# A change to a kernel

A Trainium2 kernel in raw Bass. Each change is traced through the code before it is run; then its result is given, and at the end why.

## The inputs

From the reference program:

~~~python
kernel_name = 'mk_decoder_preln_d1_seqx_r8_d90bc3'
~~~

The reference program's inputs, by name, type and shape:

~~~text
x: float32 [64, 64, 128]
ctx_1024: float32 [64, 64, 128]
L0_attn_W_DQ: float32 [128, 32]
L0_attn_b_DQ: float32 [32]
L0_attn_W_UQ: float32 [32, 1024]
L0_attn_b_UQ: float32 [1024]
L0_attn_W_DKV: float32 [128, 32]
L0_attn_b_DKV: float32 [32]
L0_attn_W_UK: float32 [32, 1024]
L0_attn_b_UK: float32 [1024]
L0_attn_W_UV: float32 [32, 1024]
L0_attn_b_UV: float32 [1024]
L0_attn_W_QR: float32 [32, 256]
L0_attn_b_QR: float32 [256]
L0_attn_W_KR: float32 [128, 32]
L0_attn_b_KR: float32 [32]
L0_attn_W_O: float32 [1024, 128]
L0_attn_b_O: float32 [128]
L0_xattn_Wg: float32 [128, 8]
L0_xattn_bg: float32 [8]
L0_xattn_W1: float32 [8, 128, 512]
L0_xattn_b1: float32 [8, 512]
L0_xattn_W2: float32 [8, 512, 128]
L0_xattn_b2: float32 [8, 128]
L0_ffn_gate_w: float32 [32, 128]
L0_ffn_gate_bias: float32 [32]
L0_ffn_w_gate: float32 [32, 64, 128]
L0_ffn_w_up: float32 [32, 64, 128]
L0_ffn_w_down: float32 [32, 128, 64]
L0_ffn_sh_gate: float32 [128, 128]
L0_ffn_sh_up: float32 [128, 128]
L0_ffn_sh_down: float32 [128, 128]
~~~

## The kernel

This version passes the check below. Parts that the changes do not touch are left out, as marked.

~~~python
import math
from contextlib import ExitStack
import concourse.bass as bass
from concourse import mybir
F32 = mybir.dt.float32
F32R = mybir.dt.float32r
U32 = mybir.dt.uint32
I32 = mybir.dt.int32
ALU = mybir.AluOpType
ACT = mybir.ActivationFunctionType
AX = mybir.AxisListType
ds = bass.ds
P = 128
T, D = 4096, 128
NT = T // P
ST = 512
NS = T // ST
TPS = ST // P
S = 64
SPT = P // S
H, DK, DC, DR = 8, 128, 32, 32
QR = DC + 1
KV = DC + DR
HP = H // 2
KR = S + QR
# ... lines 26 to 28 left out
NBK = (2 * T + E1 * (ST - 1)) // ST
NCB = NBK * FB
E2, I2 = 32, 64
NP2 = E2 // 2
NC2 = NP2 + 1
GR, GE, TOPG = 8, 4, 4
NG = NC2 // 4 * 3 + 1
NP = 6
FB2 = (0, 1, 4, 5)
# ... lines 38 to 52 stand in the diff
SM_SCALE = 1.0 / math.sqrt(DK + DR)
HUGE = 1e30
LAG1, NB1, RB1, WB, XB, BB = 4, 6, 4, 3, 3, 6
LAG2, RB2, CB2, TB2 = 3, 4, 10, 6
BEHIND, EARLY = 5, 5
SC = 4
BG = 2
NBG = NP2 // BG
SLOTS = dict(cmbA=-5, cmbB=-4, paggr=-3, prstd=-2, pnb=-1, pxn=0, pxT_ps=2, pxT=2, fxl=3, lg=4, lgS=4, back=5, sc=6, rt_a=7,
             rt_b=8, rt_c=9, rt_d=10, c_ps=14, cT=14, accS=8, tp=10, x2=12)
FIRST = dict(cmbB=4, paggr=4, pnb=5, pxn=7, pxT_ps=9, pxT=9, fxl=10, lg=12, lgS=12, back=13, sc=13, rt_a=13, rt_b=14, rt_c=15,
             rt_d=16, c_ps=18, cT=18)
def steps_at(i, p):
    steps = [(name, 1) for name, s in FIRST.items() if divmod(s, NC2) == (i, p)]
    return steps + [(name, j) for name, s in SLOTS.items() if name not in ("accS", "tp", "x2")
                    for j in [i + 1 if s >= 0 else i + 2] if s % NC2 == p and 2 <= j < NS]
def weighted_at():
    steps, done = {}, 0
    for n in range(NS * NC2):
        left = NS * NC2 - 1 - n
        last = max(1, done, n + 1 - min(BEHIND, left))
        steps[n], done = range(done, last), last
    assert done == NS * NC2
# ... lines 76 to 87 left out
def decoder_kernel(nc, x, ctx_in, W_DQ, b_DQ, W_UQ, b_UQ, W_DKV, b_DKV, W_UK, b_UK, W_UV, b_UV, W_QR, b_QR,
# ... lines 89 to 97 left out
    xs = nc.dram_tensor("x_sorted", (NBK * ST, D), F32, kind="Internal").ap()
# ... lines 99 to 101 left out
    with ExitStack() as stack:
# ... lines 103 to 105 left out
        bank = [stack.enter_context(nc.psum_tensor(f"bank{i}", [P, 512], F32)) for i in range(4)]
# ... lines 107 to 110 left out
        x_all = sb("x_all", [P, NT, D])
# ... lines 112 to 115 left out
        before = sb("before", [P, GR, GR])
# ... lines 117 to 128 left out
        with ExitStack() as outer:
# ... lines 130 to 133 left out
            obz, obb = (sb(n, [P, D]) for n in ("obz", "obb"))
# ... lines 135 to 137 left out
            bkv = sb("bkv", [2 * KV, 1])
# ... lines 139 to 162 left out
            wo_a = a("wo_a", [P, H, D])
# ... lines 164 to 177 left out
            xn = a("xn", [P, 2, TPS, D])
            xnh, xnl = (a(n, [P, ST], F32R) for n in ("xnh", "xnl"))
            cq = a("cq", [KR, 2, ST])
            kvS = a("kvS", [2 * KV, 2, ST], F32R)
            ckvD = a("ckvD", [DC, 2, TPS * SPT, 2, S])
            kst = a("kst", [KR, 2, HP, ST])
            smax, ssum, rden = (a(n, [P, NP, H, 1]) for n in ("smax", "ssum", "rden"))
            sm = a("sm", [P, NP, H * S])
            ph = a("ph", [P, H * S])
# ... lines 187 to 192 left out
        with ExitStack() as st:
# ... lines 194 to 196 left out
            xh, xl = (a(n, [P, 2, ST], F32R) for n in ("xh", "xl"))
# ... lines 198 to 233 left out
        s_rope, s_bias, s_wo = (sem(n) for n in ("rope_in", "head_biases_in", "wo_in"))
        s_xin = [sem(f"x_in{i}") for i in range(3)]
# ... lines 236 to 250 left out
        s_shift, s_exp1 = sem("router1_shifted"), sem("router1_exp")
        s_picked, s_rank, s_pos, s_eb = (
            sem(n) for n in ("router1_picked", "router1_ranks", "router1_positions", "block_experts"))
        s_rows, s_rowsS = sem("rows_spread"), sem("rows_read")
        s_hps, s_hqk, s_hv = (sem(n) for n in ("heads_transposed", "hq_and_hk", "hv"))
        s_gps, s_G, s_ops, s_N = (sem(n) for n in ("absorbed", "absorbed_read", "out_products", "out_products_read"))
# ... lines 257 to 263 stand in the diff
        F = {n: sem("f2_" + n) for n in (
            "up gate act rc t dn accS tp x2 cmb1 cmb bst pstat prstd pnb pxn pxT_ps fxh xT fxl lg lgS back sc cw c_ps cT "
            "chain").split()}
        s_cs = sem("c_rows_out")
        s_bc = [sem(f"c_broadcast{g}") for g in range(4)]
        s_out = sem("out_done")
# ... lines 270 to 286 left out
        def _(sp):
            def load_x(part):
                t = (slice(0, 8), slice(8, 16), slice(16, NT))[part]
                sp.dma_start(x_all[:, t, :], x_v[:, t, :]).then_inc(s_xin[part], 16)
            def load_ctx(i):
                sp.dma_start(ctxb[:, i, :, :], ctx_v[:, i * TPS:(i + 1) * TPS, :]).then_inc(s_ctx[i // 2], 16)
            for dst, w in ((wq_a, W_UQ), (wk_a, W_UK), (wv_a, W_UV)):
                sp.dma_start(dst[0:DC, :, :], w.rearrange("c (h k) -> c h k", h=H)).then_inc(s_heads, 16)
            load_x(0)
            sp.dma_start(wqr_a[0:DC, :, :], W_QR.rearrange("c (h r) -> c h r", h=H)).then_inc(s_rope, 16)
            sp.dma_start(wqr_a[DC:QR, :, :], b_QR.rearrange("(o h r) -> o h r", o=1, h=H)).then_inc(s_rope, 16)
# ... lines 298 to 311 stand in the diff
                         wraw[:, WB - 1, 0, :].unsqueeze(1).to_broadcast([P, NBK, F1])).then_inc(s_zero, 16)
            sp.wait_ge(s_eb, 1)
            def load_raw(g):
                if g == NG - 1:
                    for n, sh in enumerate((sh_gate, sh_up, sh_down)):
                        sp.dma_start(f2_raw(g)[:, n, :], sh).then_inc(s_late, 16)
# ... lines 318 to 323 left out
                sp.dma_start(dst, src).then_inc(s_late, 16)
            def load_expert(b):
                if b == WB - 1:
                    sp.wait_ge(s_zero, 16)
                if b >= WB:
                    sp.wait_ge(B["w1l"], b - WB + 1)
                    sp.wait_ge(B["w2l"], b - WB + 1)
                if b >= BB:
                    sp.wait_ge(B["yT"], b - BB + 1)
                e = sp.value_load(ebi[0:1, b:b + 1], min_val=0, max_val=E1 - 1)
                sp.dma_start(wraw[:, b % WB, 0, :].unsqueeze(1),
# ... lines 335 to 337 left out
                sp.dma_start(bcur[:, b % BB, :].unsqueeze(1), bT[:, ds(e, 1), :]).then_inc(s_w[b % WB], 16)
            def load_sorted(b):
                if b >= XB:
                    sp.wait_ge(B["xT_ps"], b - XB + 1)
                sp.dma_start(xg[:, b % XB, :, :], xs_v[b]).then_inc(s_xg[b % XB], 16)
            def store_sorted(b):
                sp.wait_ge(B["ysb"], b + 1)
                sp.dma_start(ys_v[b], ysb[:, b % 2, :, :]).then_inc(s_y[b % 2], 16)
            for b in range(WB):
                load_expert(b)
            for i in range(SC):
                sp.wait_ge(s_sc[i], NT // SC * 32)
# ... lines 350 to 362 left out
            def store_out(i):
                sp.wait_ge(F["x2"], i + 1)
                sp.dma_start(out_v[:, i * TPS:(i + 1) * TPS, :], x_all[:, i * TPS:(i + 1) * TPS, :]).then_inc(s_out, 16)
            def spread_c(j):
                sp.wait_ge(F["cT"], j + 1)
                for t in range(TPS):
                    sp.dma_start(cs[j][:, t * P:(t + 1) * P], cT[t * E2:(t + 1) * E2, :]).then_inc(s_cs, 16)
                sp.wait_ge(s_cs, 16 * TPS * (j + 1))
                rows = cs[j].rearrange("(k q) t -> q k t", q=2)
                for g in range(NBG):
                    at = slice(g * BG, (g + 1) * BG)
                    if j >= 1:
                        sp.wait_ge(F["t"], (j - 1) * NC2 + g * BG + 12)
                    before_it = j * NBG // 4 + g // 4
                    if before_it >= 1:
                        sp.wait_ge(s_bc[g % 4], 32 * before_it)
                    for q in range(2):
                        sp.dma_start(bcb[q * I2:(q + 1) * I2, at, :],
                                     rows[q:q + 1, at, :].to_broadcast([I2, BG, ST])).then_inc(s_bc[g % 4], 16)
# ... lines 382 to 388 left out
            sp.wait_ge(s_out, 16 * NS)
        @block.gpsimd
        def _(pool):
# ... lines 392 to 409 left out
            def rstd1(part):
                pool.wait_ge(s_stat, part + 1)
                t = slice(*PARTS[part])
                pool.tensor_tensor(mv1[:, t, 1], mv1[:, t, 1], mhalf[:, t], ALU.pow).then_inc(s_pow, 1)
# ... lines 414 to 437 left out
            def normalise_p(n):
                pool.wait_ge(A["rden"], n + 1)
                at = sm[:, n % NP, :].rearrange("p (h t) -> p h t", h=H)
                pool.tensor_tensor(at, at, rden[:, n % NP, :, :].to_broadcast([P, H, S]), ALU.mult)\
                    .then_inc(A["p"], 1)
            def rstd_pair(m):
                pool.wait_ge(A["eps"], m // 2 + 1)
                at = mva[:, (m - 1) % 8:(m - 1) % 8 + 2, 1]
                pool.tensor_tensor(at, at, mhalf[:, 0:2], ALU.pow).then_inc(A["rstd"], 1)
            def scatter(m):
                pool.wait_ge(A["xs"], m + 1)
# ... lines 449 to 451 left out
                for c in range(2):
                    pool.indirect_dma_start(out=xs, out_offset=bass.IndirectOffsetOnAxis(ap=posi[:, m, c:c + 1], axis=0),
                                            in_=xsb[:, m % SC, :], in_offset=None).then_inc(s_sc[m % SC], 16)
            def router1_positions():
                pool.wait_ge(s_cnt, 1)
                pool.wait_ge(s_base, 1)
                ch.done(pool.tensor_tensor(pa[:, :, :], pa[:, :, :], nbase[:, :].unsqueeze(2).to_broadcast([P, E1, NT]),
                                           ALU.add))
                for c, chosen in enumerate((pick, pick2)):
                    ch.done(pool.tensor_tensor(chosen[:, :, :], pa[:, :, :].rearrange("p e t -> p t e"),
                                               chosen[:, :, :], ALU.mult))
                    ch.done(pool.tensor_tensor(fold[:, :, :], chosen[:, :, 0:4], chosen[:, :, 4:8], ALU.add))
# ... lines 464 to 481 stand in the diff
            def w_high(b, part):
                if part == 0:
                    pool.wait_ge(s_w[b % WB], 48 * (b // WB + 1))
                if part == 0 and b >= 2:
                    pool.wait_ge(B["up"], FB * (b - 1))
                if part == 1 and b >= 2:
                    pool.wait_ge(B["dn"], FB * (b - 1))
                pool.tensor_scalar((W1h, W2h)[part][:, b % 2, :], wraw[:, b % WB, part, :], 1.0, 0.0, ALU.mult,
                                   ALU.add).then_inc(B[("w1h", "w2h")[part]], 1)
# ... lines 491 to 518 left out
            def rstd(j):
                pool.wait_ge(F["pstat"], j + 1)
                pool.tensor_tensor(mvp[:, :, 1], mvp[:, :, 1], meps[:, :], ALU.add).then_inc(F["prstd"], 1)
# ... lines 522 to 538 left out
        def _(act):
            def copy(dst, src):
                return act.activation(dst, src, ACT.Copy)
            for dst, b in ((wq_a, b_UQ), (wk_a, b_UK), (wv_a, b_UV)):
                act.dma_start(dst[DC:QR, :, :], b.rearrange("(o h k) -> o h k", o=1, h=H)).then_inc(s_heads, 16)
# ... lines 544 to 573 left out
            def out_absorbed():
                act.wait_ge(s_ops, 1)
                copy(Nov[:, :, :], bank[5][:, 0:2 * D].rearrange("p (k d) -> p k d", k=2))
                copy(obz[:, :], bank[5][:, 2 * D:3 * D]).then_inc(s_N, 1)
            def out_bias():
                act.wait_ge(s_ops, 2)
                copy(obb[:, :], bank[0][:, 3 * D:4 * D]).then_inc(s_N, 1)
            def normalise1(m, t):
                if m >= 2 and t == 0:
                    act.wait_ge(A["xT"], m - 1)
                at = m * TPS + t
                for part, (first, _) in enumerate(PARTS):
                    if at == first:
                        act.wait_ge(s_rstd1, part + 1)
                ins = act.activation(xn[:, m % 2, t, :], x_all[:, at, :], ACT.Identity, bias=nm1[:, at:at + 1],
                                     scale=mv1[:, at, 1:2])
                if t == TPS - 1:
                    ins.then_inc(A["xn"], 1)
            def head(name, m, part):
                q = m % 2
                if name == "xn":
                    normalise1(m, part)
                if name == "xh":
                    act.wait_ge(A["xT"], m + 1)
                    if m >= 1:
                        act.wait_ge(A["cq_ps"], m)
                    copy(xnh[:, :], bank[1][:, :]).then_inc(A["xh"], 1)
                if name == "kvS":
# ... lines 602 to 608 stand in the diff
                if name == "cqS":
                    act.wait_ge(A["cq_ps"], m + 1)
                    if m >= 2:
                        act.wait_ge(A["s_ps"], (m - 1) * TPS)
                    act.activation(cq[:, q, :], bank[3][0:KR, :], ACT.Identity, bias=bq[:, :]).then_inc(A["cq"], 1)
                if name == "kst":
                    act.wait_ge(A["k_ps"], m * HP + part + 1)
                    if m >= 2 and part == 0:
                        act.wait_ge(A["s_ps"], (m - 1) * TPS)
                    act.activation(kst[:, q, part, :], bank[2 + part % 2][0:KR, :], ACT.Identity,
                                   bias=kb[0:KR, part:part + 1]).then_inc(A["kst"], 1)
                if name == "vh":
                    act.wait_ge(A["v_ps"], m + 1)
                    if m == 0:
                        act.wait_ge(s_vzero, 1)
                    if m >= 2:
                        act.wait_ge(A["u_ps"], (m - 1) * TPS)
                    vp = bank[1][:, 0:TPS * SPT * DC].rearrange("p (b c) -> p b c", c=DC)
                    for j in range(2):
                        at = slice(j * S, (j + 1) * S)
                        ins = copy(vf[at, q, :, j, :], vp[at, :, :])
                    ins.then_inc(A["vh"], 1)
            def exponent(n):
                act.wait_ge(A["sm"], n + 1)
                at = sm[:, n % NP, :]
                act.activation(at, at, ACT.Exp, scale=SM_SCALE).then_inc(A["exp"], 1)
            def transposed_p(n):
                act.wait_ge(A["pT_ps"], n + 1)
                if n >= 1:
                    act.wait_ge(A["u_ps"], n)
                copy(ph[:, :], bank[6][:, :]).then_inc(A["ph"], 1)
# ... lines 640 to 647 left out
                for step in head_steps(n, ("vh", "kst", "kvS", "cqS", "xh", "xn")):
# ... lines 649 to 666 left out
            def sorted_high(b):
# ... lines 668 to 670 left out
                copy(xh[:, b % 2, :], bank[6][:, :]).then_inc(B["xh"], 1)
# ... lines 672 to 708 left out
            def prep_x(j):
                act.wait_ge(F["pxT_ps"], j + 1)
                copy(fxh[:, (j % 2) * ST:(j % 2 + 1) * ST], bank[7][:, :]).then_inc(F["fxh"], 1)
                copy(xTt[:, :], bank[7][:, :]).then_inc(F["xT"], 1)
# ... lines 713 to 767 left out
        def _(dve):
            tt, ts = dve.tensor_tensor, dve.tensor_scalar
# ... lines 770 to 775 left out
            def statistics(first, last):
                for t in range(first, last):
                    ins = dve.bn_stats(st6[:, t, :], x_all[:, t, :])
                ch.done(ins)
                for t in range(first, last):
                    ins = dve.bn_aggr(mv1[:, t, :], st6[:, t, :])
                ch.done(ins)
            def variance_eps(part):
                t = slice(*PARTS[part])
                ts(mv1[:, t, 1], mv1[:, t, 1], EPS, None, ALU.add).then_inc(s_stat, 1)
            def negated_mean1(part):
                dve.wait_ge(s_pow, part + 1)
                t = slice(*PARTS[part])
                dve.scalar_tensor_tensor(nm1[:, t], mv1[:, t, 0], -1.0, mv1[:, t, 1], ALU.mult, ALU.mult)\
                    .then_inc(s_rstd1, 1)
            dve.wait_ge(s_hps, 2)
            heads_k = bank[4][:, 0:H * QR].rearrange("p (h c) -> p h c", h=H)
            dve.tensor_copy(hk[:, :, :], heads_k[:, :, 0:DC])
            dve.tensor_copy(hkb[:, :, :], heads_k[:, :, DC:QR]).then_inc(s_hqk, 1)
            dve.wait_ge(s_xin[0], 16)
            statistics(0, 4)
            variance_eps(0)
            statistics(4, 8)
            negated_mean1(0)
            variance_eps(1)
            negated_mean1(1)
            dve.wait_ge(s_xin[1], 16)
            statistics(8, 16)
            variance_eps(2)
            def keys_low():
                dve.wait_ge(s_G, 1)
                tt(GB[0:KV, :, :, :].rearrange("p k j c -> p j k c"),
                   bank[3][0:KV, :].rearrange("p (j k c) -> p j k c", j=2, k=HP),
                   GA[0:KV, :, :, :].rearrange("p k j c -> p j k c").bitcast(F32), ALU.subtract).then_inc(s_gb, 1)
            def out_bias():
                dve.wait_ge(s_small, N_SMALL)
# ... lines 812 to 826 stand in the diff
                    dve.wait_ge(s_lg1, q - 1)
                dve.tensor_copy(cxT[:, q % 2, :, :], pair_banks[:, :, :]).then_inc(s_cxT, 1)
            rev_b = rev[:, :].unsqueeze(1).to_broadcast([P, NT, E1])
            def reach_top(dst, values, top):
                ch.done(dve.tensor_reduce(top[:, :, :], values, AX.X, ALU.max))
                ch.done(tt(dst[:, :, :], values, top[:, :, :].to_broadcast([P, NT, E1]), ALU.is_equal))
            def first_key(dst, k):
                ch.done(tt(dst[:, :, :], dst[:, :, :], rev_b, ALU.mult))
                ch.done(dve.tensor_reduce(k[:, :, :], dst[:, :, :], AX.X, ALU.max))
            def only_first(dst, k):
                ch.done(tt(dst[:, :, :], dst[:, :, :], k[:, :, :].to_broadcast([P, NT, E1]), ALU.is_equal))
            counts = bank[0][:, NT * E1:2 * NT * E1]
            within = bank[0][:, 0:NT * E1]
            def router1_pick():
                dve.wait_ge(s_rowsS, 1)
                dve.wait_ge(s_consts, N_CONSTS)
                for half in range(2):
                    dve.wait_ge(s_back, half + 1)
                    t = slice(half * NT // 2, (half + 1) * NT // 2)
                    tt(lgt[:, t, :], pair_banks[:, half, :].rearrange("p (t c) -> p t c", c=DC)[:, :, 0:E1],
                       bgb[:, :].unsqueeze(1).to_broadcast([P, NT // 2, E1]), ALU.add).then_inc(s_lgt, 1)
# ... lines 848 to 854 left out
            def router1_picked():
                first_key(pick2, key)
                only_first(pick2, key)
                tt(lgt[:, :, :], pick[:, :, :], pick2[:, :, :], ALU.add).then_inc(s_picked, 1)
                tt(second[:, :, :], second[:, :, :], best[:, :, :], ALU.subtract).then_inc(s_shift, 1)
            def router1_counts():
                dve.wait_ge(s_rank, 1)
                ch.done(dve.tensor_tensor_scan(cum[:, 1:1 + E1 * NT], counts,
                                               lgt[:, :, :].rearrange("p t e -> p (t e)"), 0.0, ALU.add, ALU.bypass))
                tt(pa[:, :, :].rearrange("p e t -> p (e t)"), within, cum[:, 0:E1 * NT], ALU.add).then_inc(s_cnt, 1)
            def router1_bases():
# ... lines 866 to 870 left out
                ch.done(dve.tensor_reduce(nblk[:, :], cmp8[:, :, :], AX.X, ALU.add))
                ch.done(tt(cmp8[:, :, :], nblk[:, :].unsqueeze(1).to_broadcast([P, E1, E1]), before[:, :, :], ALU.mult))
                ch.done(dve.tensor_reduce(nexc[:, :], cmp8[:, :, :], AX.X, ALU.add))
                dve.scalar_tensor_tensor(nbase[:, :], nexc[:, :], float(ST), starts, ALU.mult, ALU.subtract)\
                    .then_inc(s_base, 1)
            def router1_blocks():
                ch.done(tt(ninc[:, :], nexc[:, :], nblk[:, :], ALU.add))
                ch.done(tt(cmpb[:, :, :], ninc[:, :].unsqueeze(1).to_broadcast([P, NBK, E1]),
                           blk[:, :].unsqueeze(2).to_broadcast([P, NBK, E1]), ALU.is_le))
                ch.done(dve.tensor_reduce(ebf[:, :], cmpb[:, :, :], AX.X, ALU.add))
                ch.done(ts(ebf[:, :], ebf[:, :], float(E1 - 1), None, ALU.min))
                dve.tensor_copy(ebi[:, :], ebf[:, :]).then_inc(s_eb, 1)
            def router1_weights():
                dve.wait_ge(s_exp1, 1)
                ch.done(ts(key[:, :, :], second[:, :, :], 1.0, None, ALU.add))
                ch.done(dve.reciprocal(wts[:, :, 0:1], key[:, :, :]))
                ch.done(tt(wts[:, :, 1:2], wts[:, :, 0:1], second[:, :, :], ALU.mult))
            def router1(n):
                if n == 1:
                    out_bias()
                if n == 2:
                    router1_pick()
                if n == 3:
# ... lines 894 to 899 stand in the diff
                    router1_blocks()
# ... lines 901 to 908 stand in the diff
            def head(name, m, part):
                q = m % 2
                if name == "xl":
# ... lines 912 to 918 stand in the diff
            def residual1(n):
                dve.wait_ge(A["xo"], n // TPS + 1)
                dve.wait_ge(A["o_ps"], n + 1)
                xr = x_all[:, n, :]
                tt(xr, xr, bank[0][:, 0:D], ALU.add).then_inc(A["x1"], 1)
            def scaled(m):
                dve.wait_ge(A["rstd"], m // 2 + 1)
                if m >= SC:
                    dve.wait_ge(s_sc[m % SC], 32 * (m // SC))
                ts(xsb[:, m % SC, :], x_all[:, m, :], mva[:, m % 8, 0:1], mva[:, m % 8, 1:2],
                   ALU.subtract, ALU.mult).then_inc(A["xs"], 1)
            def summed(n):
                b = n % NP
                dve.wait_ge(A["exp"], n + 1)
                dve.tensor_reduce(ssum[:, b, :, :], sm[:, b, :].rearrange("p (h t) -> p h t", h=H), AX.X, ALU.add)\
                    .then_inc(A["sum"], 1)
            def maximum(n):
                b = n % NP
                banked = score_banks[:, :, 0:HP * S].rearrange("p j (k t) -> p j k t", k=HP)
                top = smax[:, b, :, :].rearrange("p (j k) o -> p j k o", j=2)
                dve.wait_ge(A["s_ps"], n + 1)
                dve.tensor_reduce(top, banked, AX.X, ALU.max).then_inc(A["max"], 1)
                dve.wait_ge(A["max"], n + 1)
                if n >= NP:
                    dve.wait_ge(A["pT_ps"], n - NP + 1)
                tt(sm[:, b, :].rearrange("p (j k t) -> p j k t", j=2, k=HP), banked, top.to_broadcast([P, 2, HP, S]),
                   ALU.subtract).then_inc(A["sm"], 1)
            for n in range(-LEAD, NT + TAIL):
                if n == -8:
# ... lines 948 to 976 stand in the diff
                    if o % 2 == 1:
                        dve.wait_ge(A["mva"], o + 1)
                        at = mva[:, (o - 1) % 8:(o - 1) % 8 + 2, 1]
# ... lines 980 to 992 stand in the diff
                tt(xl[:, b % 2, :], bank[6][:, :], xh[:, b % 2, :].bitcast(F32), ALU.subtract).then_inc(B["xl"], 1)
            def w1_low(b):
                dve.wait_ge(B["w1h"], b + 1)
                tt(W1l[:, b % 2, :], wraw[:, b % WB, 0, :], W1h[:, b % 2, :].bitcast(F32), ALU.subtract)\
                    .then_inc(B["w1l"], 1)
            w1_low(0)
            sorted_low(0)
            for n in range(NCB):
# ... lines 1001 to 1006 left out
                tt(h1l[:, n % NB1, :], r1[:, n % RB1, :], h1h[:, n % NB1, :].bitcast(F32), ALU.subtract)\
# ... lines 1008 to 1020 left out
            def combine(j, h):
                dve.wait_ge(s_yg[j % 2][h], 64 * (j // 2 + 1))
                for c in range(2):
                    if c == 1:
                        dve.wait_ge(F["cmb1"], 2 * j + h + 1)
                    for t in (2 * h, 2 * h + 1):
                        xr = x_all[:, j * TPS + t, :]
# ... lines 1028 to 1047 left out
            def low_x(j):
                dve.wait_ge(F["fxh"], j + 1)
                dve.wait_ge(F["xT"], j + 1)
                at = slice((j % 2) * ST, (j % 2 + 1) * ST)
                tt(fxl[:, at], bank[7][:, :], fxh[:, at].bitcast(F32), ALU.subtract).then_inc(F["fxl"], 1)
            def residual(j):
                dve.wait_ge(F["tp"], j + 1)
                xr = x_all[:, j * TPS:(j + 1) * TPS, :]
                tt(xr, xr, bank[7][:, :].rearrange("p (t d) -> p t d", t=TPS), ALU.add).then_inc(F["x2"], 1)
# ... lines 1057 to 1100 left out
            def gated(n):
# ... lines 1102 to 1105 left out
                tt(rc_s[:, n % CB2, :], r_s[:, n % RB2, :], bank[3 + n % 3][:, :], ALU.mult).then_inc(F["rc"], 1)
            def weighted(n):
# ... lines 1108 to 1117 left out
                tt(t_s[:, n % TB2, :], rc_s[:, n % CB2, :], bcb[:, p - 1, :], ALU.mult).then_inc(F["t"], 1)
# ... lines 1119 to 1132 left out
            for i in range(NS):
# ... lines 1134 to 1144 left out
            residual(NS - 1)
        @block.tensor
        def _(pe):
            mm = pe.matmul
            def transpose(dst, src):
                n = src.shape[0]
                return pe.transpose(dst, src, ident[0:n, 0:n])
            def unread(where, count):
# ... lines 1153 to 1165 stand in the diff
                    mm(bank[3][r * S:r * S + DC, h * S:(h + 1) * S], hk[:, h, :], hq[:, h, :], start=True, stop=True)
            pe.wait_ge(s_rope, 16 * 2)
            for h in range(H):
                for r in range(2):
                    mm(bank[3][r * S + DC:(r + 1) * S, h * S:(h + 1) * S], wqr_a[:, h, :], ident[0:QR, 0:S],
                       start=True, stop=True)
            for h in range(H):
# ... lines 1173 to 1179 stand in the diff
                for at, r in ((64, gbrow), (48, brow)):
                    mm(bank[0][:, at:at + r.shape[1]], ones_r[:, :], r[:, :], start=True, stop=True)
                transpose(bank[0][:, 0:NC1], b1f[:, :])
                transpose(bank[0][:, 192:192 + E1], b2r[:, :])
                transpose(bank[0][:, 128:128 + E2], gwf[:, :]).then_inc(s_rows, 1)
            def context(q):
# ... lines 1186 to 1192 left out
            def logits1(q):
# ... lines 1194 to 1199 left out
                for i in range(2):
                    at = i * P
# ... lines 1202 to 1211 left out
            def out_absorbed():
                pe.wait_ge(s_hv, 1)
                pe.wait_ge(s_wo, 16)
                pe.wait_ge(s_G, 2)
                for h in range(H):
                    at = slice(h % 4 * DC, (h % 4 + 1) * DC)
                    mm(bank[5][at, h // 4 * D:(h // 4 + 1) * D], hv[:, h, :], wo_a[:, h, :], start=True, stop=True)
                for h in range(H):
                    at = slice(h % 4 * DC, (h % 4 + 1) * DC)
                    ins = mm(bank[5][at, 2 * D:3 * D], hvb[:, h, :], wo_a[:, h, :], start=(h < 4), stop=(h >= 4))
                ins.then_inc(s_ops, 1)
            def out_bias():
                pe.wait_ge(s_consts, N_CONSTS)
                pe.wait_ge(s_orow, 1)
                pe.wait_ge(s_lgT, NQ)
                mm(bank[0][:, 3 * D:4 * D], onesM[:, :], obz[:, :], start=True, stop=True).then_inc(s_ops, 1)
# ... lines 1228 to 1233 stand in the diff
            def three(dst, wh, wl, xh, xl, start=True, stop=True):
                mm(dst, wh, xh, start=start, stop=False)
                mm(dst, wh, xl, start=False, stop=False)
                return mm(dst, wl, xh, start=False, stop=stop)
            def blocks(ap, b):
                return ap.rearrange("p (c b s) -> p c b s", b=SPT, s=S)[:, :, b, :]
            def head(name, m, part):
                q = m % 2
                if name == "xT":
                    pe.wait_ge(A["xn"], m + 1)
                    if m >= 2:
                        pe.wait_ge(A["vh"], m - 1)
                    for t in range(TPS):
                        ins = transpose(bank[1][:, t * P:(t + 1) * P], xn[:, q, t, :])
                    ins.then_inc(A["xT"], 1)
                if name == "kv":
                    pe.wait_ge(A["xl"], m + 1)
                    if m == 0:
                        pe.wait_ge(s_gsplit, 1)
                    if m >= 1:
                        pe.wait_ge(A["kst"], (m - 1) * HP + 3)
                    three(bank[2][:, :], wkvh[:, :], wkvl[:, :], xnh[:, :], xnl[:, :]).then_inc(A["kv_ps"], 1)
                if name == "cq":
                    if m >= 1:
                        pe.wait_ge(A["kst"], m * HP)
                    three(bank[3][0:KR, :], wdqh[:, :], wdql[:, :], xnh[:, :], xnl[:, :]).then_inc(A["cq_ps"], 1)
                if name == "keys":
                    if part == 0:
                        pe.wait_ge(A["kv"], m + 1)
                        if m == 0:
                            pe.wait_ge(s_gb, 1)
                    if part == 1:
                        pe.wait_ge(A["cq"], m + 1)
                    if part >= 2:
                        pe.wait_ge(A["kst"], m * HP + part - 1)
                    dst = bank[2 + part % 2][0:KR, :]
                    for g, start in ((GA, True), (GB, False)):
                        ins = mm(dst, g[:, part, :, :].rearrange("p j c -> p (j c)")[:, 0:KR], kvS[:, q, :],
                                 start=start, stop=not start)
                    ins.then_inc(A["k_ps"], 1)
                if name == "v":
                    pe.wait_ge(A["kvh"], m + 1)
                    pe.wait_ge(A["xl"], min(m + 2, NS))
                    for b in range(TPS * SPT):
                        ins = transpose(bank[1][:, b * DC:(b + 1) * DC],
# ... lines 1279 to 1287 stand in the diff
                    ins = mm(bank[0][:, 0:D], uS[:, c, :], Nov[:, c, :], start=(c == 0), stop=(c == 1))
                ins.then_inc(A["o_ps"], 1)
            def transposed_p(n):
                if n < NV:
                    pe.wait_ge(A["p"], n + 1)
                else:
                    pe.wait_ge(A["pv"], n - NV + 1)
                if n == 0:
                    pe.wait_ge(s_lgt, 1)
                if n >= 1:
                    pe.wait_ge(A["ph"], n)
                for c in range(H // 2):
                    ins = transpose(bank[6][:, c * P:(c + 1) * P], sm[:, n % NP, c * P:(c + 1) * P])
                ins.then_inc(A["pT_ps"], 1)
            def values(n):
                m, t = n // TPS, n % TPS
                if t == 0:
                    pe.wait_ge(A["vh"], m + 1)
                pe.wait_ge(A["ph"], n + 1)
                if n == 0:
                    pe.wait_ge(s_N, 2)
# ... lines 1309 to 1311 left out
                for b in range(SPT):
                    for c in range(2):
                        p_c = ph[:, :].rearrange("p (k c b s) -> p k c b s", c=2, b=SPT, s=S)[:, :, c, b, :]
                        ins = mm(blocks(bank[7][c * S:(c + 1) * S, 0:2 * P], b),
# ... lines 1316 to 1318 left out
            def score(n):
                m, t = n // TPS, n % TPS
                if t == 0:
                    pe.wait_ge(A["kst"], (m + 1) * HP)
                    pe.wait_ge(A["cq"], m + 1)
                if n == 0:
                    pe.wait_ge(s_G, 2)
                    pe.wait_ge(s_N, 1)
                if n >= 1:
                    pe.wait_ge(A["sm"], n)
                for b in range(SPT):
                    at = slice(t * P + b * S, t * P + (b + 1) * S)
                    for j in range(2):
                        rows = slice(j * S, j * S + QR)
                        ins = mm(score_banks[b * S:(b + 1) * S, j, 0:HP * S].rearrange("p (k t) -> p k t", k=HP),
# ... lines 1334 to 1340 stand in the diff
                for step in head_steps(n, ("xT", "kv", "cq", "keys", "v")):
# ... lines 1342 to 1347 stand in the diff
                    logits1(CTX["product"].index(n))
                if n in CTX["back"]:
                    logits_back(CTX["back"].index(n))
                if n in CTX["turn"]:
                    context(CTX["turn"].index(n))
                if n == -6:
# ... lines 1354 to 1359 stand in the diff
                    ranks()
            pe.wait_ge(A["x1"], NT)
            for m in range(NT - 6, NT):
                pe.wait_ge(s_sc[m % SC], 32 * (m // SC + 1))
                for c in range(9):
                    mm(bank[0][:, c % 3 * D:(c % 3 + 1) * D], tri[:, :], onesM[:, :], start=True, stop=True)
            def to_features(b):
                pe.wait_ge(s_xg[b % XB], 16 * (b // XB + 1))
                if b >= 1:
                    pe.wait_ge(B["xl"], b)
# ... lines 1370 to 1372 left out
            def expert_up(n):
                b, c = n // FB, n % FB
                if c == 0:
                    pe.wait_ge(B["xl"], b + 1)
# ... lines 1377 to 1379 left out
                at = slice(c * P, (c + 1) * P)
                three(gate_bank1(n)[:, :], W1h[:, b % 2, at], W1l[:, b % 2, at], xh[:, b % 2, :], xl[:, b % 2, :])\
                    .then_inc(B["up"], 1)
            def expert_down(n):
# ... lines 1384 to 1389 left out
                at = slice(c * P, (c + 1) * P)
# ... lines 1391 to 1420 left out
            def up_product(i, p):
                n, w = i * NC2 + p, weights_of(p)
                at = slice((i % 2) * ST, (i % 2 + 1) * ST)
# ... lines 1424 to 1453 left out
            def prep_logits(j):
                pe.wait_ge(F["xT"], j + 1)
# ... lines 1456 to 1518 left out
~~~

## The check

Each version is built for the chip and then run in the instruction-level simulator with its race detector on. The run must end, and the outputs must be finite and agree with the reference within bounds. A version can fail by a data race, a semaphore race, a deadlock, NaN or inf, wrong values, a read of memory that it has not written, or a refusal by the build. The simulator fills memory that was never written with NaN and refuses most reads of bytes that still belong to an earlier tile.

## Change 1, to the kernel above

~~~diff
--- before.py
+++ after.py
@@ -38,15 +38,16 @@
 SCALE2 = 2.5
 EPS = 1e-5
 HEAD = dict(xn=((-12, 0), (-11, 1), (-9, 2), (-9, 3)), xT=((-7, 0),), xh=((-6, 0),), xl=((-6, 0),), kv=((-5, 0),),
-            cq=((-5, 0),), kvS=((-4, 0),), cqS=((-3, 0),), kvlo=((-3, 0),),
+            cq=((-5, 0),), kvS=((-4, 0),), cqS=((-3, 0),), kvlo=((-4, 0),),
             keys=((-3, 0), (-3, 1), (-2, 2), (-2, 3)), kst=((-2, 0), (-2, 1), (-1, 2), (-1, 3)), v=((0, 0),), vh=((1, 0),))
-LAG = dict(exp=1, sum=2, norm=3, pT=4, u=5, out=6, rstd=7, xs=9, scatter=9)
+LAG = dict(exp=1, sum=1, norm=2, pT=3, u=4, out=5, rstd=6, xs=8, scatter=8)
 LEAD = 12
 TAIL = 10
+PB = 4
 NV = NT - 3
 NQ = 4
 CTX = dict(turn=(-6, -4, -3, -2), copy=(-4, -3, -2, -1), product=(-3, -2, -1, 0), read=(-2, -1, 0, 1), back=(1, 2))
-PARTS = ((0, 4), (4, 8), (8, 16), (16, 24), (24, 32))
+PARTS = ((0, 4), (4, 8), (8, 16), (16, 32))
 def head_steps(n, names):
     return [(name, (n - offset) // TPS, part) for name in names for offset, part in HEAD[name]
             if (n - offset) % TPS == 0 and 0 <= (n - offset) // TPS < NS]
@@ -257,7 +258,7 @@
         s_gsplit, s_gb, s_orow, s_cnt = sem("attn_weights_split"), sem("keys_low"), sem("orow"), sem("counts_read")
         s_f2ps, s_f2h, s_f2l = sem("f2_transposed"), sem("f2_high"), sem("f2_low")
         A = {n: sem("at_" + n) for n in (
-            "xn xo xT xh xl kv_ps kvh kv cq_ps cq k_ps kst v_ps vh s_ps max sm exp sum rden p pv pT_ps ph "
+            "xn xo xT xh xl kv_ps kvs kvh kv cq_ps cq k_ps kst v_ps vh s_ps max sm exp sum rden p pv pT_ps ph "
             "u_ps uh o_ps x1 bst mva eps rstd xs").split()}
         B = {n: sem("f1_" + n) for n in (
             "xT_ps xh xl up r hh hl dn yT yt_ps ysb w1h w1l w2h w2l").split()}
@@ -298,14 +299,14 @@
             load_x(1)
             for i in range(0, 4):
                 load_ctx(i)
-            sp.dma_start(wo_a[:, :, :], W_O.rearrange("(h k) d -> k h d", h=H)).then_inc(s_wo, 16)
             for dst, src in ((wg_a[:, 0:E1], Wg), (brow[:, :], row(bg)), (gbrow[:, :], row(gate_bias)),
                              (b1f[:, :], b1.rearrange("e (b p) -> (e b) p", p=P)), (gwf[:, :], gate_w),
                              (b2r[:, :], b2), (bo_row[:, :], row(b_O))):
                 sp.dma_start(dst, src).then_inc(s_small, 16)
+            load_x(2)
+            sp.dma_start(wo_a[:, :, :], W_O.rearrange("(h k) d -> k h d", h=H)).then_inc(s_wo, 16)
             for i in range(4, NS):
                 load_ctx(i)
-            load_x(2)
             sp.wait_ge(s_ctx[NQ - 1], 32)
             sp.wait_ge(s_zsrc, 1)
             sp.dma_start(xs_v.rearrange("b p t d -> p b (t d)"),
@@ -464,18 +465,23 @@
                     ch.done(pool.tensor_tensor(fold[:, :, 0:2], fold[:, :, 0:2], fold[:, :, 2:4], ALU.add))
                     ch.done(pool.tensor_tensor(posf[:, :, c:c + 1], fold[:, :, 0:1], fold[:, :, 1:2], ALU.add))
                 pool.tensor_copy(posi[:, :, :], posf[:, :, :]).then_inc(s_pos, 1)
+            def add_out_bias(m):
+                pool.wait_ge(A["xn"], m + 1)
+                xr = x_all[:, m * TPS:(m + 1) * TPS, :]
+                pool.tensor_tensor(xr, xr, obb[:, :].unsqueeze(1).to_broadcast([P, TPS, D]), ALU.add).then_inc(A["xo"], 1)
             for n in range(NT + TAIL):
                 m = n - LAG["norm"]
                 if 0 <= m < NV:
                     normalise_p(m)
-                if n == 1:
-                    rstd1(3)
-                if n == 7:
-                    rstd1(4)
-                    router1_positions()
+                if n == 4:
+                    pool.wait_ge(s_N, 2)
+                if 4 <= n < 4 + PB:
+                    add_out_bias(n - 4)
                 m = n - LAG["rstd"]
                 if 0 <= m < NT and m % 2 == 1:
                     rstd_pair(m)
+                if n == 7:
+                    router1_positions()
                 m = n - LAG["scatter"]
                 if 0 <= m < NT:
                     scatter(m)
@@ -602,7 +608,7 @@
                     act.wait_ge(A["kv_ps"], m + 1)
                     if m == 0:
                         act.wait_ge(s_bias, N_BIAS)
-                    act.activation(kvS[:, q, :], bank[2][:, :], ACT.Identity, bias=bkv[:, :])
+                    act.activation(kvS[:, q, :], bank[2][:, :], ACT.Identity, bias=bkv[:, :]).then_inc(A["kvs"], 1)
                     act.activation(ckvD[:, q, :, :, :], bank[2][0:DC, :].rearrange("p (b s) -> p b s", s=S).unsqueeze(2)
                                    .to_broadcast([DC, TPS * SPT, 2, S]), ACT.Identity, bias=bkv[0:DC, :])\
                         .then_inc(A["kvh"], 1)
@@ -812,15 +818,14 @@
                 dve.wait_ge(s_N, 1)
                 tt(obz[0:1, :], obz[0:1, :], bo_row[:, :], ALU.add).then_inc(s_orow, 1)
             def statistics_rest(n):
+                if n == -4:
+                    dve.wait_ge(s_xin[2], 16)
+                if -4 <= n <= -1:
+                    statistics(32 + 4 * n, 36 + 4 * n)
                 if n == -1:
-                    dve.wait_ge(s_xin[2], 16)
-                if n in (-1, 0, 5, 6):
-                    first = {-1: 16, 0: 20, 5: 24, 6: 28}[n]
-                    statistics(first, first + 4)
-                if n in (0, 6):
-                    variance_eps(3 if n == 0 else 4)
-                if n in (3, 8):
-                    negated_mean1(3 if n == 3 else 4)
+                    variance_eps(3)
+                if n == 2:
+                    negated_mean1(3)
             def context(q):
                 dve.wait_ge(s_ctp, q + 1)
                 if q >= 2:
@@ -894,6 +899,8 @@
                     router1_pick2()
                 if n == 4:
                     router1_picked()
+                if n == 5:
+                    router1_counts()
                 if n == 6:
                     router1_bases()
                 if n == 10:
@@ -901,8 +908,6 @@
                 if n == NT + 2:
                     router1_weights()
             def add_out_bias(m):
-                if m == 0:
-                    dve.wait_ge(s_N, 2)
                 dve.wait_ge(A["xn"], m + 1)
                 xr = x_all[:, m * TPS:(m + 1) * TPS, :]
                 tt(xr, xr, obb[:, :].unsqueeze(1).to_broadcast([P, TPS, D]), ALU.add).then_inc(A["xo"], 1)
@@ -912,7 +917,7 @@
                     dve.wait_ge(A["xh"], m + 1)
                     tt(xnl[:, :], bank[1][:, :], xnh[:, :].bitcast(F32), ALU.subtract).then_inc(A["xl"], 1)
                 if name == "kvlo":
-                    dve.wait_ge(A["kvh"], m + 1)
+                    dve.wait_ge(A["kvs"], m + 1)
                     at = kvS[KV:2 * KV, q, :]
                     dve.scalar_tensor_tensor(at, bank[2][KV:2 * KV, :], bkv[KV:2 * KV, :], at.bitcast(F32),
                                              ALU.add, ALU.subtract).then_inc(A["kv"], 1)
@@ -948,29 +953,13 @@
                     keys_low()
                     negated_mean1(2)
                 o, u, m = n - LAG["out"], n - LAG["sum"], n - LAG["xs"]
-                if n == 6:
-                    router1_counts()
                 if 0 <= o < NT:
                     residual1(o)
-                if n == 0:
-                    head("kvlo", 1, 0)
-                for name, j, part in head_steps(n, ("kvlo",)):
-                    if j != 1:
-                        head(name, j, part)
-                if 0 <= u < NT:
-                    summed(u)
                 if 0 <= m < NT:
                     scaled(m)
                 if 0 <= o < NT:
                     dve.wait_ge(A["x1"], o + 1)
                     dve.bn_stats(st6a[:, o % 2, :], x_all[:, o, :]).then_inc(A["bst"], 1)
-                if 0 <= u < NT:
-                    dve.wait_ge(A["sum"], u + 1)
-                    dve.reciprocal(rden[:, u % NP, :, :], ssum[:, u % NP, :, :]).then_inc(A["rden"], 1)
-                    if u >= NV:
-                        dve.wait_ge(A["rden"], u + 1)
-                        at = sm[:, u % NP, :].rearrange("p (h t) -> p h t", h=H)
-                        tt(at, at, rden[:, u % NP, :, :].to_broadcast([P, H, S]), ALU.mult).then_inc(A["pv"], 1)
                 if 0 <= o < NT:
                     dve.wait_ge(A["bst"], o + 1)
                     dve.bn_aggr(mva[:, o % 8, :], st6a[:, o % 2, :]).then_inc(A["mva"], 1)
@@ -980,13 +969,22 @@
                         ts(at, at, EPS, None, ALU.add).then_inc(A["eps"], 1)
                 if 0 <= n < NT:
                     maximum(n)
-                for step in head_steps(n, ("xl",)):
+                for step in head_steps(n, ("xl", "kvlo")):
                     head(*step)
+                if 0 <= u < NT:
+                    summed(u)
+                if 0 <= u < NT:
+                    dve.wait_ge(A["sum"], u + 1)
+                    dve.reciprocal(rden[:, u % NP, :, :], ssum[:, u % NP, :, :]).then_inc(A["rden"], 1)
+                    if u >= NV:
+                        dve.wait_ge(A["rden"], u + 1)
+                        at = sm[:, u % NP, :].rearrange("p (h t) -> p h t", h=H)
+                        tt(at, at, rden[:, u % NP, :, :].to_broadcast([P, H, S]), ALU.mult).then_inc(A["pv"], 1)
                 if n in CTX["copy"]:
                     context(CTX["copy"].index(n))
                 statistics_rest(n)
                 router1(n)
-                if n % TPS == 0 and 4 <= n < NT + 4:
+                if n % TPS == 0 and PB <= (n - 4) // TPS < NS:
                     add_out_bias((n - 4) // TPS)
             def sorted_low(b):
                 dve.wait_ge(B["xh"], b + 1)
@@ -1153,13 +1151,13 @@
                 for _ in range(count):
                     mm(where[:, 0:P], ident[:, :], ident[:, :], start=True, stop=True)
             pe.wait_ge(s_ident, 1)
-            unread(bank[6], 14)
+            unread(bank[6], 5)
             pe.wait_ge(s_heads, 16 * 6)
             for n, w in enumerate((wq_a, wk_a, wv_a)):
                 for h in range(H):
                     ins = transpose(bank[3 + n][:, h * QR:(h + 1) * QR], w[:, h, :])
                 ins.then_inc(s_hps, 1)
-            unread(bank[6], 4)
+            unread(bank[6], 2)
             pe.wait_ge(s_hqk, 2)
             for h in range(H):
                 for r in range(2):
@@ -1173,7 +1171,7 @@
                 j, k = h // HP, h % HP
                 ins = mm(bank[4][j * S:(j + 1) * S, k:k + 1], hq[:, h, :], hkb[:, h, :], start=True, stop=True)
             ins.then_inc(s_gps, 1)
-            unread(bank[6], 8)
+            unread(bank[6], 3)
             def spread_rows():
                 pe.wait_ge(s_consts, 3)
                 pe.wait_ge(s_small, N_SMALL)
@@ -1228,6 +1226,7 @@
             def ranks():
                 pe.wait_ge(s_picked, 1)
                 pe.wait_ge(s_N, 2)
+                pe.wait_ge(A["x1"], 1)
                 chosen = lgt[:, :, :].rearrange("p t e -> p e t")
                 mm(bank[0][:, 0:NT * E1], tri[:, :], chosen, start=True, stop=True)
                 mm(bank[0][:, NT * E1:2 * NT * E1], onesM[:, :], chosen, start=True, stop=True).then_inc(s_rank, 1)
@@ -1279,9 +1278,9 @@
                                         ckvD[:, q, b, :, :].rearrange("p j s -> p (j s)"))
                     ins.then_inc(A["v_ps"], 1)
             def output(n):
-                if n == 0:
+                if n == 1:
                     pe.wait_ge(s_cnt, 1)
-                else:
+                if n >= 1:
                     pe.wait_ge(A["x1"], n)
                 pe.wait_ge(A["uh"], n + 1)
                 for c in range(2):
@@ -1334,7 +1333,7 @@
                                  cq[rows, m % 2, at], kst[rows, m % 2, :, at], start=True, stop=True)
                 ins.then_inc(A["s_ps"], 1)
             for n in range(-LEAD, NT + TAIL):
-                if 0 <= n - LAG["out"] < NT:
+                if 0 <= n - LAG["out"] < NT and n != 6:
                     output(n - LAG["out"])
                 if 0 <= n - LAG["pT"] < NT:
                     transposed_p(n - LAG["pT"])
@@ -1342,6 +1341,8 @@
                     head(*step)
                 if 0 <= n - LAG["u"] < NT:
                     values(n - LAG["u"])
+                if n == 6:
+                    output(n - LAG["out"])
                 if 0 <= n < NT:
                     score(n)
                 if n in CTX["product"]:
@@ -1354,6 +1355,8 @@
                     spread_rows()
                 if n == -3:
                     out_absorbed()
+                if n == 2:
+                    unread(bank[0], 4)
                 if n == 3:
                     out_bias()
                 if n == 5:
~~~

### Trace

1. Hunks in order.
 - Constants: `kvlo` offset -3 to -4; LAG sum 1, norm 2, pT 3, u 4, out 5, rstd 6, xs 8, scatter 8; `PB = 4`; `PARTS` goes from five entries to four, the last (16, 32).
 - Semaphores: new `A["kvs"]`.
 - sp: `load_x(2)` and the `wo_a` load change places around `s_small` and the later context loads.
 - pool: new `add_out_bias`, run at n = 4..7 on x_all and obb, counting `A["xo"]`; the calls `rstd1(3)` and `rstd1(4)` go; `router1_positions` stays at n = 7, after `rstd_pair`.
 - act: the kvS activation now increments `kvs`.
 - dve: `statistics_rest` spans -4..-1, with `variance_eps(3)` at -1 and `negated_mean1(3)` at 2; `router1_counts` moves into `router1` at 5; `kvlo` waits on `kvs`; `summed` and the reciprocal come after `maximum`; `add_out_bias` only for m = 4..7.
 - tensor: fewer `unread` matmuls; `unread(bank[0], 4)` at n = 2; `ranks` waits `x1` 1; `output(1)` waits `s_cnt` and comes after `values` at n = 6.

2. sp order. `load_x(2)` has no wait and increments `s_xin[2]` once by 16. DVE waits `s_xin[2]` at 16 at n = -4. The sp wait on `s_ctx[NQ - 1]` still follows all context loads. `wo_a` is read after `s_wo` 16. Nothing here closes a cycle in the printed lines.

3. Statistics ranges. At n = -4, -3, -2, -1 the calls are (16,20), (20,24), (24,28), (28,32), so all sixteen remaining tiles are covered. `variance_eps(3)` at -1 takes `PARTS[3]` = (16,32) and raises `s_stat` to 4. The index 3 is legal in a four-entry tuple.

4. Who performs the power for part 3? `rstd1(part)` waits `s_stat` at part + 1 and increments `s_pow` by one. The consumer is `negated_mean1(3)`, called by DVE at n = 2, whose first line is `dve.wait_ge(s_pow, part + 1)`, that is 4. In the passing code the pool loop called `rstd1(3)` at n = 1 and `rstd1(4)` at n = 7, and DVE waited for 4 and then 5.
   The new pool loop is printed whole: `normalise_p`, the wait on `s_N`, `add_out_bias`, `rstd_pair`, `router1_positions`, `scatter`. No `rstd1` remains in it.

5. Could unprinted pool lines supply the call? They are unchanged. Before the change they had to bring `s_pow` to 3 through parts 0, 1 and 2, since DVE waits `s_pow` 1, 2 and 3 for those parts. Part 3 in them as well would have applied ALU.pow twice to `mv1[:, 16:24, 1]`, which the passing version cannot tolerate. A call count derived from `len(PARTS)` could only have yielded three with five entries, and would not grow with four. So `s_pow` ends at 3.
   No other printed instruction increments it: `rstd_pair` increments `A["rstd"]`, and the FFN `rstd` increments `F["prstd"]`.

6. Effect of the missing call. DVE stops at n = 2 in `statistics_rest`, after `maximum(2)` and `summed(1)`, waiting for `s_pow` 4. It never reaches `router1(2)`, hence no `s_lgt`. PE `transposed_p(0)` at n = 3 waits `s_lgt` 1 and stops. Pool has `rden` 2, so `normalise_p(2)` at n = 4 waits `rden` 3 and stops. ACT stops in its own `transposed_p(0)` at n = 3, which needs `pT_ps` 1. The wait can be met on no schedule.

7. `A["xo"]`, raised by two engines. Pool gives 1..4 at n = 4..7. DVE gives 5..8 from n = 20. Before n = 20, DVE at n = 17 runs `residual1(12)`, which waits `xo` 4, so its increments follow pool's. `obb` is guarded on pool by the `s_N` 2 wait at n = 4. `xn` 1..4 is raised by ACT by n = 3. A pool add of SBUF operands is legal.

8. bank[0] around n = 5. `output(0)` writes columns 0:128. It follows `uh` 1, which follows `values(0)` with `s_N` 2, so ACT's read of the bias columns is over. `ranks` waits `x1` 1, so DVE has read output 0. `router1_counts` at n = 5 waits `s_rank` and gives `s_cnt`; `output(1)` waits for it. `unread(bank[0], 4)` at n = 2 follows `logits_back(1)`, whose lines are left out, as are the reads of the spread rows. `values(0)` now comes at n = 4, and the place of ACT's `out_bias` call is not printed either.

9. `kvs` and bank[2]. ACT's ckvD copy reads `bank[2][0:DC]`, while `kvlo` reads partitions 64 to 127. The Trainium skill's PSUM page says that different quadrants of one bank may be accessed together, so this pair is clean.
   Is the next writer held back? `keys` part 0 writes `bank[2][0:97]` after only `A["kv"]`, which now follows `kvs` and no longer `kvh`. For m >= 1, up to 6, PE has first passed `xT(m+1)`, waiting `vh` m, and ACT issues that vh after the ckvD copy. The skill describes ACT's queue as strict FIFO.
   For m = 0, `xT(1)` waits only `xn` 2, produced at ACT n = -5, before kvS(0) at n = -4. `s_gb` does not come from that copy. The copy covers 1024 elements per partition against 512 for `kvlo`. So a read by ACT and a write by PE of the same PSUM bytes are unordered in the printed lines; PE's `context` lines are left out.

10. Remaining places. `mva` uses eight slots; `scaled(m)` at n = m + 8 runs three tiles behind aggregation. `sm` has six slots, with `maximum` waiting on `pT_ps`. Both hold with the shorter lags.

11. Weighing. Two faults stand. The unordered ACT read against `keys(0, 0)` comes earlier in program order, but some PE waits before it are unprinted. The missing `rstd1(3)` leaves `s_pow` at 3 against a wait for 4 on every schedule, and no unseen unchanged line can mend it without breaking the earlier version. The forecast is a hang at DVE n = 2, with a data race on bank[2] as the alternative report.

Verdict before the run: it deadlocks (chance of passing: 4 in 100).

### Result

The version failed with a data race.

~~~text
PsumBankConflict: PSUM bank conflict (core 0): PE WRITE(bank2) and the earlier Activation READ(bank2) both use PSUM bank 2, partitions 0-31, and nothing orders them: the earlier instruction is Activation instruction #24 and engine PE is only synchronized with Activation instructions through #23.
Prior Instruction I-2150 : ACT Activation out=[dt.float32@ckvD_set:[[2048, 32], [1, 1024]]] in=[dt.float32@bank2_set:[[512, 32], [64, 8], [0, 2], [1, 64]], dt.float32@bkv_set:[[1, 32], [1, 1]], 1, 0] func=ActivationFunctionType.Identity  update:S[at_kvh]++1
Current Instruction I-6641 :  PE Matmult wait:S[keys_low]>=1 out=[dt.float32@bank2_set:[[512, 97], [1, 512]]] in=[dt.float32r@kvS_set:[[1024, 128], [1, 512]], dt.float32r@GA_set:[[512, 128], [1, 97]]] start_tensor_calc=True stop_tensor_calc=False tile_size=(128, 128) tile_position=(0, 0) 
~~~

## Trying a fix

Step 9 found it: I-6641 is `keys(0, 0)` writing `bank[2]`, I-2150 the ckvD copy, ACT #24; `kvs` synchronises only through #23. A repair must restore the `kvh` wait on PE, leaving `kvlo` early. Steps 4 to 6 found the missing `rstd1(3)`, mended too.

~~~diff
--- before.py
+++ after.py
@@ -474,4 +474,6 @@
                 if 0 <= m < NV:
                     normalise_p(m)
+                if n == 1:
+                    rstd1(3)
                 if n == 4:
                     pool.wait_ge(s_N, 2)
@@ -1260,4 +1262,5 @@
                     if part == 0:
                         pe.wait_ge(A["kv"], m + 1)
+                        pe.wait_ge(A["kvh"], m + 1)
                         if m == 0:
                             pe.wait_ge(s_gb, 1)
~~~

`kvh` m + 1 rises when the ckvD copy ends, and ACT reaches it without `keys(m, 0)`, so the wait closes the race and no cycle. `rstd1(3)` at pool n = 1 follows DVE's `variance_eps(3)` at -1 and brings `s_pow` to 4 for `negated_mean1(3)` at 2. The risk left lies in unprinted lines: the place of ACT's `out_bias` against `values(0)` at n = 4, and the bank[0] readers before `unread(bank[0], 4)`. Passing is likelier than not. Chance of passing: 77 in 100.

The patched version passed the check.

The run confirms the two hunks together, one a wait and one a call; neither was run alone, so the hang that `rstd1(3)` prevents stays a reading of the code, and the patched version was not run on a chip. The `kvh` wait cures the race. It is a new wait in `keys` and not a restored one, since the order used to come through DVE's `kvlo`, and it is not the only repair, as the try's "must" has it. It gives up any overlap of the ckvD copy with `keys` part 0 and keeps the early `kvlo`. Issuing that copy before the `kvS` activation would also order it, at the price of the early `kvs`.

## Why change 1 failed

The PSUM page's rule decides: two engines on one bank and quadrant need an order. Before the change `kvlo` waited for `kvh`, so `kv` carried the end of the copy to PE.

The second fault's rule is that a wait for a count needs as many increments: `s_pow` needs one `rstd1` per part.

A chip would be exposed too: by the pages' timings the copy takes roughly 1.1 µs and `kvlo` about 0.7 µs, so `PSUM_COLLISION` is possible wherever no other wait of PE holds `keys` back for longer (not run).

The trace in hindsight. Step 9 found the exact pair. The false step is 11, which ranked the hang first although the race comes earlier in program order, because "some PE waits before it are unprinted", and called the race merely "the alternative report". The `keys` for m = 0 run at PE n = -3, while DVE meets `s_pow` 4 only at n = 2. The race detector asks for an order, not an overlap, and the printed waits of `keys` part 0 carry none past `kvs`.

Steps 4 to 6 hold in the printed code. The hang itself was not run, and the patched version does not have the fault, since it calls `rstd1(3)` at pool n = 1. Step 9 also left m = 7 unexamined: no `xT(8)` exists. The patched wait covers every m.

To carry over. When a wait is moved to an earlier increment so that one consumer starts sooner, check every later instruction, on any engine, that relied on it transitively for the reads and writes the old increment covered. If two faults stand, rank them by where each is met in the loop, and count a missing order as a failure without needing overlap.
